# A change to a kernel

A Trainium2 kernel in raw Bass for eight cores. Each change is traced through the code before it is run; then its result is given, and at the end why.

## The inputs

From the reference program:

~~~python
kernel_name = 'mk_conv_seq_d4_conv_nchw192_r4_0d51c8'
~~~

The reference program's inputs, by name, type and shape, before any split over the cores:

~~~text
x: float32 [8, 48, 16, 16]
L0_conv_norm1_g: float32 [48]
L0_conv_norm1_b: float32 [48]
L0_conv_qkv_w: float32 [144, 48]
L0_conv_qkv_b: float32 [144]
L0_conv_proj_w: float32 [48, 48]
L0_conv_proj_b: float32 [48]
L0_conv_rpb_table: float32 [225, 6]
L0_conv_temperature: float32 [6, 1, 1]
L0_conv_norm2_g: float32 [48]
L0_conv_norm2_b: float32 [48]
L0_conv_fc1_w: float32 [192, 48]
L0_conv_fc1_b: float32 [192]
L0_conv_fc2_w: float32 [48, 192]
L0_conv_fc2_b: float32 [48]
L1_conv_gamma: float32 [48]
L1_conv_beta: float32 [48]
L1_conv_w_qkv: float32 [144, 48]
L1_conv_w_dw: float32 [144, 1, 3, 3]
L1_conv_b_dw: float32 [144]
L1_conv_w_proj: float32 [48, 48]
L1_conv_temperature: float32 [8, 1, 1]
L2_conv_x_proj_weight: float32 [4, 38, 48]
L2_conv_dt_projs_weight: float32 [4, 48, 6]
L2_conv_dt_projs_bias: float32 [4, 48]
L2_conv_A_logs: float32 [192, 16]
L2_conv_Ds: float32 [192]
L2_conv_ln_g: float32 [1, 48, 1, 1]
L2_conv_ln_b: float32 [1, 48, 1, 1]
L3_conv_norm1_g: float32 [48]
L3_conv_norm1_b: float32 [48]
L3_conv_w_sed: float32 [16, 48, 48]
L3_conv_proj_w: float32 [48, 48]
L3_conv_proj_b: float32 [48]
L3_conv_norm2_g: float32 [48]
L3_conv_norm2_b: float32 [48]
L3_conv_fc1_w: float32 [48, 192]
L3_conv_fc1_b: float32 [192]
L3_conv_fc2_w: float32 [192, 48]
L3_conv_fc2_b: float32 [48]
~~~

## The kernel

This version passes the check below. Parts that the changes do not touch are left out, as marked.

~~~python
from contextlib import ExitStack
import numpy as np
import concourse.bass as bass
import concourse.mybir as mybir
F32 = mybir.dt.float32
F32R = mybir.dt.float32r
BF16 = mybir.dt.bfloat16
I32 = mybir.dt.int32
ALU = mybir.AluOpType
ACT = mybir.ActivationFunctionType
AX = mybir.AxisListType
CORES = 8
C = 48
SIDE = 16
TOK = SIDE * SIDE
HT = TOK // 2
HB = 64
R = HB + C
# ... lines 19 to 21 left out
WT = WS * WS
# ... lines 23 to 43 left out
NST, RDT, KDIR = 16, 6, 4
DB = 8
EB = C // DB
CB = 2
NCB = EB // CB
NCHUNK = KDIR * NCB
POS = 16
NWIN = TOK // POS
# ... lines 52 to 77 left out
PLACE = {name: (g, *MAPS[g][0][name]) for g, parts in GROUPS.items() for name, _ in parts}
GAMMAS = ("a_g1", "a_g2", "b_g", "c_g", "d_g1", "d_g2")
def build(nc, drams, out):
    ctx = ExitStack()
    with ctx:
        def sb(name, shape, dt=F32):
            return ctx.enter_context(nc.sbuf_tensor(name, shape, dt))
# ... lines 85 to 88 left out
        half_rows = [slice(0, C), slice(HB, HB + C)]
        def w(name, rows=slice(0, R), part=0, n=None):
            g, at, size = PLACE[name]
            n = size if n is None else n
            return tiles[g][rows, at + part * n:at + (part + 1) * n]
# ... lines 94 to 127 left out
        low = sb("low", [128, H0, WT])
# ... lines 129 to 144 left out
        xp = sb("xp", [R, 2, PROWS * SIDE])
# ... lines 146 to 156 left out
        xb = sb("xb", [R, HT])
        xbt = sb("xbt", [R, HT])
        x_dup = sb("x_dup", [R, TOK])
        wdt = sb("wdt", [R, 2, 2, 128])
        wrep = sb("wrep", [R, 4 * KDIR, DB, NST])
        a_col = sb("a_col", [128, KDIR * EB])
        d_sum = sb("d_sum", [R, 1])
        skip = sb("skip", [R, 2 * HB])
# ... lines 165 to 172 stand in the diff
        drive = sb("drive", [128, NB, CB, TOK])
        state = sb("state", [128, NB, CB, TOK])
        weighed = sb("weighed", [128, NB, CB, TOK])
        xc = sb("xc", [R, HT])
        xn3 = sb("xn3", [R, POS, NWIN])
# ... lines 178 to 182 left out
        psum = ctx.enter_context(nc.psum_tensor("psum", [128, 8 * 512], F32))
        bank = [psum[:, i * 512:(i + 1) * 512] for i in range(8)]
        S = {name: sem(name) for name in (
            "first_in norm_in qk_in window_in conv_in step_in scan_in mix_in out_stored idle_set wqk_set a_w1_set d_w1_set centre_set "
            "cd_set fold_mm folded w2_folded biased_copied below_set xnb_set x2b_set x3b_set cent_copied halved_set tmask_set zeroed dropped_set wc_set wrep_set "
            "a_exp a_neg d_sum_set skip_set selr_set qk_mm v_mm qk_squared len_mm len_floor len_root len_root2 len_step qk_united "
            "qk_normed kx_even kx_odd v_copied score_mm biased_mm top_a8 top_cut top_b_first logit_set logit_less row_max "
            "prob_exp prob_T prob_Tc_dve prob_Tc_act av_mm av_rden av_normed o_T o_copied proj_mm x2_set fc1_mm gelu_set fc2_mm l0_out img_dve "
# ... lines 191 to 197 stand in the diff
        class Norm:
            def __init__(self, number, cent, var, width=HT):
                self.at, self.cent, self.var = number + 1, bank[cent][0:R, 0:width], bank[var][0:R, 0:width]
# ... lines 201 to 207 stand in the diff
        def norm_variance(pe, n):
            pe.wait_ge(N["sq"], n.at)
            pe.matmul(n.var, w("avg"), sq[:, n.n], start=True, stop=True).then_inc(N["var"], 1)
# ... lines 211 to 218 left out
        def norm_squares(dve, n, count):
# ... lines 220 to 222 left out
            dve.tensor_tensor(sq[:, n.n], n.cent, cent_sb[:, n.n], ALU.mult).then_inc(N["sq"], 1)
        def norm_vector(dve, n):
            dve.wait_ge(N["root"], n.at)
            dve.tensor_tensor(unit[:, n.n], n.cent, root[:, n.n], ALU.mult).then_inc(N["unit"], 1)
            dve.wait_ge(N["root2"], n.at)
            dve.scalar_tensor_tensor(out=step[:, n.n], in0=n.var, scalar=EPS, in1=root2[:, n.n],
                                     op0=ALU.add, op1=ALU.mult).then_inc(N["step"], 1)
            dve.wait_ge(N["step"], n.at)
            dve.wait_ge(N["unit"], n.at)
            dve.scalar_tensor_tensor(out=scaled[:, n.n], in0=step[:, n.n], scalar=-3.0, in1=unit[:, n.n],
                                     op0=ALU.add, op1=ALU.mult).then_inc(N["scaled"], 1)
            dve.wait_ge(N["scaled"], n.at)
        def norm_out(dve, n, dst, beta):
            norm_vector(dve, n)
            dve.tensor_scalar(dst, scaled[:, n.n], n.gamma, w(beta), ALU.mult, ALU.add).then_inc(N["out"], 1)
# ... lines 238 to 252 left out
        def place_image(half, copy, upper):
            dy, dx = ((1, 1), (1, -1)) [upper] if copy == 0 else ((1, 0), (0, 0))[upper]
            at = (half * WS + dy) * SIDE
            dst = xp[half_rows[upper], copy, at:at + HT].rearrange("p (r w) -> p r w", w=SIDE)
            src = scaled[half_rows[half], 0:HT].rearrange("p (r w) -> p r w", w=SIDE)
            return dst[:, :, max(dx, 0):SIDE + min(dx, 0)], src[:, :, max(-dx, 0):SIDE - max(dx, 0)]
# ... lines 259 to 279 left out
        S2_BANK, NPROB = (1, 2, 3, 5), 4
        NS2 = len(S2_BANK)
        AV1, LESS = 4, 0
# ... lines 283 to 302 stand in the diff
            return ap[:, half * HT:(half + 1) * HT]
        def turned(ap):
            return ap.rearrange("p (r w) -> p w r", w=SIDE)
        BC_BANK = 4
        def by_half(first, at=0):
            return psum[:, first * 512:(first + 2) * 512].rearrange("p (s n) -> p s n", s=2)[:, :, at:at + HT]
        def halves(ap):
# ... lines 310 to 321 stand in the diff
                weighed_i, state_i = halves(weighed_i), halves(state_i)
            return engine.tensor_tensor(weighed_i, state_i, c, ALU.mult)
        def weigh_states(engine, n, c):
            return engine.tensor_tensor(weighed[:, n % NB, :, :], state[:, n % NB, :, :], c.unsqueeze(1).to_broadcast([128, CB, TOK]), ALU.mult)
        def of_parity(src, z, by_column):
            return src.rearrange("p (w z h) -> p z w h", z=2, h=SIDE)[:, z] if by_column else src[:, z::2]
        def y_of_parity(z, by_column):
            y = bank[Y][z * HB:(z + 1) * HB, 0:HT]
            return y.rearrange("p (h w) -> p w h", h=SIDE) if by_column else y
        SIGNS = 7
        MIX_DVE, MIX_ACT, MIX_POOL = ((0, 0), (1, 0)), ((0, 1),), ((1, 1),)
        def place_mix(z, upper):
            dst = xn3[half_rows[upper], :, :].rearrange("p (a b z) n -> p z b a n", a=4, b=2)[:, 1 - z if upper else z]
            return dst, scaled[half_rows[z], 0:HT].rearrange("p (b a n) -> p b a n", b=2, a=4)
# ... lines 336 to 341 left out
        LESS_AT = (0, 1, 2, 3, 0)
        def max_parts(g):
            return [numbers(0)[:, :, slice(*LESS_HEADS[g]), i] for i in range(2)]
        def less_rows(g):
            return slice(LESS_HEADS[g][0] % HG1 * HB, ((LESS_HEADS[g][1] - 1) % HG1 + 1) * HB)
        def less_copy(g):
            rows, at = less_rows(g), LESS_AT[g] * 128
            return q_less[rows, LESS_HEADS[g][0] // HG1, :], bank[LESS][rows, at:at + 128].bitcast(BF16)
        def numbers(side):
            return wide[:, 0:4 * SIDE_AT].rearrange("p (m s h x) -> p m s h x", m=2, s=2, h=H1)[:, :, side, :, NPLACE:NPLACE + 2]
# ... lines 352 to 359 stand in the diff
        IMG_POOL = ((0, 1, 1), (1, 1, 1))
        block = ctx.enter_context(nc.Block())
        @block.sync
        def _(sync):
            for g in ("first", "norm", "qk", "window", "step", "conv", "scan", "mix"):
# ... lines 365 to 369 left out
        def _(pe):
            def keep_clock(products, free, quarters=4):
                for _ in range(products):
                    pe.matmul(bank[free][:, 0:quarters * 128], idle[:, :], idle[:, :].unsqueeze(1).to_broadcast([128, quarters, 128]), start=True, stop=True)
# ... lines 374 to 382 left out
            def shift(beta):
                return w(beta).to_broadcast([R, HT])
# ... lines 385 to 594 left out
            def step_sizes(pair, odd):
                for half in range(2):
                    rows = half_rows[half]
# ... lines 598 to 616 stand in the diff
            pe.wait_ge(S["xbt_set"], 1)
            step_sizes(0, 1)
# ... lines 619 to 648 stand in the diff
                    mm = pe.matmul(y_of_parity(z, d % 2), w("selc", all_rows, q * CB + i, HB), of_parity(weighed[:, n % NB, i, :], z, d % 2),
                                   start=False, stop=n == LAST and i == CB - 1)
                return mm
            def sum_states(n):
                pe.wait_ge(S["weighed_set"], n + 1)
# ... lines 654 to 689 stand in the diff
            keep_clock(1, DL_BANK[0])
            pe.wait_ge(S["weighed_first"], 1)
            sum_block(LAST - 1, 0)
            pe.wait_ge(S["last_weighed"], 1)
            sum_block(LAST, 0)
            pe.wait_ge(S["weighed_set"], LAST)
            sum_block(LAST - 1, 1).then_inc(S["y_mm"], 1)
            pe.wait_ge(S["last_weighed"], 2)
            sum_block(LAST, 1).then_inc(S["y_mm"], 1)
# ... lines 699 to 714 left out
            for to, half_weights in ((bank[5], lambda z: ident[0:R, z * HB:(z + 1) * HB]), (bank[6], lambda z: w("centre2", part=z, n=HB))):
# ... lines 716 to 722 left out
            for jp in SIGNED_ORDER:
                if jp < DVE_JP:
                    pe.wait_ge(S["signed_dve"], jp + 1)
                else:
                    pe.wait_ge(S["signed_pool"], jp - DVE_JP + 1)
# ... lines 728 to 749 left out
        def _(act):
# ... lines 751 to 810 left out
            for half, copy, upper in IMG_ACT:
                dst, src = place_image(half, copy, upper)
                act.activation(dst, src, ACT.Identity, scale=halved[half_rows[half], 2:3], bias=w("b_b", half_rows[half])).then_inc(S["img_act"], 1)
            act.preload_act_table_set("natural_log_exp_and_others")
            def place_high(m):
                act.wait_ge(S["high1"], m + 1)
                act.activation(skewed(m).rearrange("p s h (n d) -> p s h n d", d=D1),
                               by_head(chigh[:, m, :]).unsqueeze(3).to_broadcast([128, 2, H1, 3, D1]), ACT.Copy).then_inc(S["split1"], 1)
            def place_middle(m):
                act.wait_ge(S["res1"], m + 1)
                act.activation(placed(m, 0, QPLACE[1]), by_head(cres[:, m, :])[:, 0].unsqueeze(2).to_broadcast([128, H1, 2, D1]), ACT.Copy).then_inc(S["split2_q"], 1)
# ... lines 822 to 826 left out
            for m in range(2):
                act.activation(v1_cells(m, 0), bank[2 + m][:, 2 * C:QKV].rearrange("p (h d) -> p h d", d=D1), ACT.Copy).then_inc(S["v1_copied"], 1)
            act.wait_ge(S["spread_mm"], 1)
            act.activation(qk_st[:, 0, 1, :], spread(0, 1).bitcast(BF16), ACT.Copy).then_inc(S["spread_first"], 1)
            for hp in range(1, HP1):
                act.wait_ge(S["spread_mm"], hp + 1)
                act.activation(qk_st[:, hp, :, :].rearrange("p s n -> p (s n)"), bank[4 + hp][:, 0:TOK].bitcast(BF16), ACT.Copy).then_inc(S["spread_act"], 1)
            act.wait_ge(S["less_mm"], 1)
            act.activation(q_less[:, 0, :], bank[LESS][:, 0:128].bitcast(BF16), ACT.Copy).then_inc(S["less_first"], 1)
# ... lines 836 to 841 left out
            act.activation(av1[:, :], bank[AV1][:, 0:HT], ACT.Copy).then_inc(S["av1_copied"], 1)
# ... lines 843 to 845 left out
            for half in range(2):
                act.activation(x_dup[half_rows[0], half * HT:(half + 1) * HT], xb[half_rows[half], :], ACT.Copy).then_inc(S["xdup_act"], 1)
            def soft_plus(p):
                act.wait_ge(S["z_mm"], 2 * p + 2)
                act.wait_ge(S["dt_bias_set"], 1)
# ... lines 851 to 879 stand in the diff
                a.then_inc(S["decay_set"], 1)
            soft_plus(0)
# ... lines 882 to 900 stand in the diff
            act.wait_ge(S["zeroed"], NZERO)
            for z, upper in MIX_ACT:
                dst, src = place_mix(z, upper)
                act.activation(dst, src, ACT.Identity, scale=halved[half_rows[z], 4:5], bias=w("d_b1", half_rows[z])).then_inc(S["img_act"], 1)
# ... lines 905 to 914 left out
        def _(dve):
            dve.memset(idle[:, :], 0.0).then_inc(S["idle_set"], 1)
            dve.wait_ge(S["norm_in"], 16)
            dve.tensor_scalar(halved[:, :], w("gammas"), -0.5, None, ALU.mult).then_inc(S["halved_set"], 1)
            norm_out(dve, norm0, xn[:, :], "a_b1")
            dve.wait_ge(S["qk_in"], 16)
            dve.tensor_scalar(tmask[:, :], w("headmask"), w("a_temp"), 0.25, ALU.mult, ALU.mult).then_inc(S["tmask_set"], 1)
# ... lines 922 to 924 left out
            def unite(i):
                t = KEYS_FIRST[i]
                dve.wait_ge(S["len_root"], i + 1)
                dve.tensor_tensor(qk_unit[:, own_cols(t)], bank[2 + 4 * t][0:R, 0:HT], qk_root[:, own_cols(t)], ALU.mult).then_inc(S["qk_united"], 1)
            def step_of_length(i):
# ... lines 930 to 932 left out
                dve.tensor_tensor(qk_step[:, own_cols(t)], qk_len[:, own_cols(t)], qk_root2[:, own_cols(t)], ALU.mult).then_inc(S["len_step"], 1)
            def unit_length(i):
# ... lines 935 to 937 left out
                dve.scalar_tensor_tensor(out=qk_n[:, own_cols(t)], in0=qk_step[:, own_cols(t)], scalar=-3.0, in1=qk_unit[:, own_cols(t)],
                                         op0=ALU.add, op1=ALU.mult).then_inc(S["qk_normed"], 1)
# ... lines 940 to 1000 left out
            dve.tensor_copy(selr[:, :], w("selr")).then_inc(S["selr_set"], 1)
# ... lines 1002 to 1020 left out
            for half, copy, upper in IMG_DVE:
                dst, src = place_image(half, copy, upper)
# ... lines 1023 to 1028 left out
            def split_middle(m):
                dve.wait_ge(S["res1"], m + 1)
                dve.tensor_copy(placed(m, 1, KPLACE[1]), by_head(cres[:, m, :])[:, 1].unsqueeze(2).to_broadcast([128, H1, 2, D1])).then_inc(S["split2_k"], 1)
            def split_low(m):
# ... lines 1033 to 1036 left out
                dve.tensor_tensor(placed(m, 1, KPLACE[2])[:, :, 0, :], rest[:, 1], placed(m, 1, KPLACE[1])[:, :, 0, :], ALU.subtract).then_inc(S["split3"], 1)
# ... lines 1038 to 1062 left out
            dve.tensor_tensor(on1[:, :], av1[0:R, :], rden1[:, :], ALU.mult).then_inc(S["normed1"], 1)
            dve.wait_ge(S["proj1_mm"], 1)
            dve.wait_ge(S["l0_out"], 1)
            dve.tensor_tensor(xb[:, :], bank[7][0:R, 0:HT], xa[:, :], ALU.add).then_inc(S["l1_out"], 1)
            dve.tensor_tensor(xbt[:, :].rearrange("p (w r) -> p w r", w=SIDE), turned(bank[7][0:R, 0:HT]), turned(xa[:, :]), ALU.add).then_inc(S["xbt_set"], 1)
            up, down = half_rows
            dve.wait_ge(S["delta_set"], 1)
# ... lines 1070 to 1120 stand in the diff
                weigh_block(dve, LAST, i, by_half(BC_BANK, HT)).then_inc(S["last_weighed"], 1)
            norm_vector(dve, norm2)
            dve.wait_ge(S["cd_set"], 1)
            dve.tensor_scalar(xc[:, :], scaled[:, 0:HT], norm2.gamma, cd_shift[:, 0:1], ALU.mult, ALU.add).then_inc(N["out"], 1)
            norm_vector(dve, norm3)
            dve.wait_ge(S["mix_in"], 16)
            for z, upper in MIX_DVE:
                dst, src = place_mix(z, upper)
                dve.tensor_scalar(dst, src, halved[half_rows[z], 4:5], w("d_b1", half_rows[z]), ALU.mult, ALU.add).then_inc(S["img_dve"], 1)
# ... lines 1130 to 1133 left out
            for jp in range(DVE_JP):
                dve.tensor_tensor(signed[:, jp, :, :], xn3[:, :, :], bank[SIGNS][0:R, jp * POS:(jp + 1) * POS].unsqueeze(2).to_broadcast([R, POS, NWIN]),
                                  ALU.mult).then_inc(S["signed_dve"], 1)
# ... lines 1137 to 1144 left out
        def _(pool):
            for i, (dst, value) in enumerate(FILLS):
                if i:
                    pool.wait_ge(S["zeroed"], i)
                pool.memset(dst, value).then_inc(S["zeroed"], 1)
# ... lines 1150 to 1152 left out
            pool.tensor_scalar(low[:, :, :], heads(w("a_rpb", all_rows)), 1.0, -TOPK_DROP, ALU.mult, ALU.add).then_inc(S["dropped_set"], 1)
            pool.wait_ge(S["conv_in"], 16)
            pool.tensor_tensor(wt[:, :], w("b_wqkv"), w("b_temp"), ALU.mult).then_inc(S["wc_set"], 1)
            pool.wait_ge(S["wc_set"], 1)
            pool.tensor_tensor(bias_t[:, :], w("b_bias", slice(0, 1)), w("b_temp", slice(0, 1)), ALU.mult).then_inc(S["wc_set"], 1)
            pool.wait_ge(S["wc_set"], 2)
            pool.tensor_tensor(wc[:, :, :], w("b_wdw").rearrange("p (t n) -> p t n", t=NTP), wt[:, :].unsqueeze(1).to_broadcast([R, NTP, QKV]),
                               ALU.mult).then_inc(S["wc_set"], 1)
# ... lines 1161 to 1164 left out
            pool.tensor_copy(wrep[:, :, :, :], w("c_wbc").rearrange("p (d n) -> p d n", n=NST).unsqueeze(2)
                             .to_broadcast([R, 4 * KDIR, DB, NST])).then_inc(S["wrep_set"], 1)
# ... lines 1167 to 1175 left out
            for half, copy, upper in IMG_POOL:
                dst, src = place_image(half, copy, upper)
                if half:
                    pool.wait_ge(S["img_pool"], half)
                pool.tensor_scalar(dst, src, halved[half_rows[half], 2:3], w("b_b", half_rows[half]), ALU.mult, ALU.add).then_inc(S["img_pool"], 1)
            pool.wait_ge(S["img_pool"], 2)
            pool.wait_ge(S["spread_mm"], HP1)
            for g, of in enumerate(LESS_HEADS):
                mine = nmx1[:, :, slice(*of)]
# ... lines 1185 to 1191 left out
                pool.tensor_tensor(max_parts(g)[1], mine, max_parts(g)[0], ALU.subtract).then_inc(S["mx_mid"], 1)
            pool.wait_ge(S["mx_mid"], len(LESS_HEADS))
            pool.wait_ge(S["l1_out"], 1)
            for half in range(2):
                if half:
# ... lines 1197 to 1248 stand in the diff
                    weigh_block(pool, n, 0, c).then_inc(S["weighed_first"], 1)
                    pool.wait_ge(S["weighed_first"], 1)
                    weigh_block(pool, n, 1, c).then_inc(S["weighed_set"], 1)
            pool.wait_ge(S["weighed_set"], LAST)
            pool.wait_ge(S["mix_in"], 16)
            pool.wait_ge(N["scaled"], 5)
            for i, (z, upper) in enumerate(MIX_POOL):
                if i:
                    pool.wait_ge(S["img_pool"], len(IMG_POOL) + i)
                dst, src = place_mix(z, upper)
                pool.tensor_scalar(dst, src, halved[half_rows[z], 4:5], w("d_b1", half_rows[z]), ALU.mult, ALU.add).then_inc(S["img_pool"], 1)
# ... lines 1260 to 1262 left out
            for jp in range(DVE_JP, JP):
                pool.tensor_tensor(signed[:, jp, :, :], xn3[:, :, :], w("sign", part=jp, n=POS).unsqueeze(2).to_broadcast([R, POS, NWIN]),
                                   ALU.mult).then_inc(S["signed_pool"], 1)
def _cd_sign_table(n):
# ... lines 1267 to 1271 left out
    def mult(a, b):
# ... lines 1273 to 1279 left out
def _layouts(v):
# ... lines 1281 to 1285 left out
        for half in range(2):
            put(name)[half * HB:half * HB + C] = np.reshape(value, (C, n))
    def matrix(name, value):
        for half in range(2):
# ... lines 1290 to 1307 left out
    for half in range(2):
# ... lines 1309 to 1311 left out
        for to in (0, HB):
# ... lines 1313 to 1329 left out
        for half in range(2):
# ... lines 1331 to 1339 left out
        for half in range(2):
            put(name)[ONE, half * HB:half * HB + C] = qkvb[t * C:(t + 1) * C]
    column("a_temp", np.repeat(a["temperature"].reshape(H0), D0))
    for half in range(2):
# ... lines 1344 to 1349 left out
    for half in range(2):
# ... lines 1351 to 1360 left out
    for half in range(2):
        rows = slice(half * HB, half * HB + C)
        put("b_wqkv")[rows] = b["w_qkv"].T
        for part, taps in enumerate(TAP_PARTS):
# ... lines 1365 to 1372 left out
        for half in range(2):
# ... lines 1374 to 1378 left out
    for half in range(2):
        for which in range(2):
# ... lines 1381 to 1386 left out
        for half in range(2):
# ... lines 1388 to 1393 left out
def kernel(**inputs):
# ... lines 1395 to 1403 left out
    _, at, n = PLACE["x"]
# ... lines 1405 to 1407 left out
        for half in range(2):
# ... lines 1409 to 1411 left out
    halves = np.stack([r["out"] for r in results])
    y = np.stack([halves[:, 0:C], halves[:, HB:HB + C]], axis=2).reshape(CORES, C, 4, 4, 4, 4)
    return np.ascontiguousarray(y.transpose(0, 1, 4, 2, 5, 3)).reshape(CORES, C, SIDE, SIDE)
~~~

## The check

Each version is built for the chip and then run in the instruction-level simulator with its race detector on. The run must end, and the outputs must be finite and agree with the reference within bounds. A version can fail by a data race, a semaphore race, a deadlock, NaN or inf, wrong values, a read of memory that it has not written, or a refusal by the build. The simulator fills memory that was never written with NaN and refuses most reads of bytes that still belong to an earlier tile.

## Change 1, to the kernel above

~~~diff
--- before.py
+++ after.py
@@ -165,8 +165,8 @@
         selr = sb("selr", [R, EB * 128], F32R)
         delta = sb("delta", [R, 2, TOK])
         du = sb("du", [R, 2, TOK])
-        dl_hl = sb("dl_hl", [R, KDIR, TOK], F32R)
-        du_hl = sb("du_hl", [R, KDIR, TOK], F32R)
+        dl_hl = sb("dl_hl", [R, 2, KDIR // 2, TOK], F32R)
+        du_hl = sb("du_hl", [R, 2, KDIR // 2, TOK], F32R)
         rep = sb("rep", [128, KDIR, 2, TOK])
         NB = 4
         assert CB == 2
@@ -191,7 +191,7 @@
             "img_act img_pool ident_b_set k_ones conv_mm high1 split1 res1 split2_q split2_k split3 spread_mm "
             "spread_first spread_act spread_dve v1_copied s1_mm s1_max mx_hi mx_mid less_mm less_first less_copied s2_mm exp1 av1_mm v1_zeroed v1_ones "
             "av1_copied sums_mm rden1_set normed1 proj1_mm l1_out wd_mm wd_set z_mm xbt_set xdup_act xdup_pool bc_mm b_first c_first bc_copied delta_set du_set "
-            "dl_hi dl_lo_first dl_lo du_hi_first du_hi du_lo_first du_lo dl_rep du_rep dt_bias_set decay_set drive_set state_set weighed_set weighed_first last_weighed y_mm dl_hi_first dl_rep_first b_mm state_first decay_first signed_dve signed_pool "
+            "dl_hi dl_lo du_hi du_lo dl_rep du_rep dt_bias_set decay_set drive_set drive_copied drive_pool state_set weighed_set weighed_first last_weighed y_mm dl_rep_first du_rep_first b_mm state_first decay_first signed_dve signed_pool "
             "signs_set sed_mm sed_gelu out_set "
         ).split()}
         N = {n: sem(f"norm_{n}") for n in "cent sq var root root2 unit step scaled out".split()}
@@ -201,7 +201,7 @@
                 self.n = slice(0, width)
                 self.gamma = halved[:, number:number + 1]
                 self.centred = (S["y_mm"], NCHUNK) if number == 3 else (N["cent"], number + (number < 3))
-        Y, DL_BANK, DU_BANK = 1, (2, 3, 6), (7, 0)
+        Y, DL_BANK, DU_BANK = 1, (3, 2, 6), (7, 0)
         NDL = len(DL_BANK)
         norm0, norm0b, norm1 = Norm(0, 0, 1), Norm(1, 0, 1), Norm(2, 0, 1)
         norm2, norm3, norm3b = Norm(3, Y, 0), Norm(4, 2, 3), Norm(5, 6, 7)
@@ -283,20 +283,35 @@
         def v1_cells(m, ones):
             first, width, n = ((0, HB + D1, D1), (C, HB + 1, 1))[ones]
             return v1[:, m, first:first + H1 * width].rearrange("p (h x) -> p h x", x=width)[:, :, 0:n]
-        TURN = (0, 1, 3, 2)
+        TURN = ((0, 1), (3, 2))
+        NPAIR = NCHUNK // 2
         def chunk(n):
-            return TURN[n // NCB], n % NCB
+            pair, second = n // 2, n % 2
+            return TURN[pair // NCB][second], pair % NCB
         LAST = NCHUNK - 1
+        POOL_DRIVES = (3, 9)
+        def drive_done(n):
+            if n in POOL_DRIVES:
+                return S["drive_pool"], POOL_DRIVES.index(n) + 1
+            return S["drive_set"], CB + n - sum(k < n for k in POOL_DRIVES)
+        def drive_free(n):
+            if n in POOL_DRIVES:
+                return S["drive_copied"], POOL_DRIVES.index(n) + 1
+            return drive_done(n)
         def decay_at(n):
             return bank[DL_BANK[n % NDL]]
         def decay_block(n, i):
             return (bank[DL_BANK[2]] if n == 0 and i == 0 else decay_at(n))[:, i * TOK:(i + 1) * TOK]
-        def drive_block(i):
-            return bank[DU_BANK[i]][:, i * TOK:(i + 1) * TOK]
+        def drive_at(n):
+            return bank[DU_BANK[n % 2]]
+        def drive_block(n, i):
+            if n == 0 and i == 1:
+                return bank[Y][:, HT:HT + TOK]
+            return drive_at(n)[:, i * TOK:(i + 1) * TOK]
         def restart_column(n):
-            return TOK - (n // NCB >= 2)
-        def moving_steps(d):
-            return slice(1, TOK) if d < 2 else slice(0, TOK - 1)
+            return TOK - (n // 2 >= NCB)
+        def moving_steps(phase):
+            return slice(0, TOK - 1) if phase else slice(1, TOK)
         def along(ap, half, by_column):
             if by_column:
                 return ap.rearrange("p (w h) -> p w h", w=SIDE)[:, :, half * WS:(half + 1) * WS]
@@ -310,12 +325,16 @@
             return ap.rearrange("p (s n) -> p s n", s=2)
         def column_major(ap):
             return ap.rearrange("p (s w h) -> p w s h", s=2, w=SIDE)
-        def copied_bc(engine_copy, turn, which):
-            d = TURN[turn]
+        def bc_at(d, which):
+            return d % 2 * TOK + which * HT
+        def copied_bc(engine_copy, d, which):
             if d % 2:
                 dst = rep[:, d, which, :].rearrange("p (w s h) -> p s w h", s=2, w=SIDE)
-                return engine_copy(dst, by_half(BC_BANK, which * HT).rearrange("p s (w h) -> p s w h", w=SIDE))
-            return engine_copy(halves(rep[:, d, which, :]), by_half(BC_BANK, which * HT))
+                return engine_copy(dst, by_half(BC_BANK, bc_at(d, which)).rearrange("p s (w h) -> p s w h", w=SIDE))
+            return engine_copy(halves(rep[:, d, which, :]), by_half(BC_BANK, bc_at(d, which)))
+        def drive_in(engine, n):
+            of = drive[:, n % NB, :, :] if n in POOL_DRIVES else drive_at(n).rearrange("p (i n) -> p i n", i=CB)
+            return engine.tensor_tensor(drive[:, n % NB, :, :], of, rep[:, chunk(n)[0], 0, :].unsqueeze(1).to_broadcast([128, CB, TOK]), ALU.mult)
         def weigh_block(engine, n, i, c):
             weighed_i, state_i = weighed[:, n % NB, i, :], state[:, n % NB, i, :]
             if n == LAST:
@@ -352,8 +371,8 @@
         FILLS = (
             (vj[:, :, :, :, 2 * D0:AVW], 0.0), (vj[0:HB, :, :, :, 2 * D0], 1.0), (vj[HB:128, :, :, :, 2 * D0 + 1], 1.0),
             (on0[:, :], 0.0), (xp[:, :, :], 0.0), (wide[:, :], 0.0), (one_row[:, :], 1.0), (on1[:, :], 0.0),
-            (dl_hl[32:64, :, :].bitcast(F32), 0.0), (du_hl[32:64, :, :].bitcast(F32), 0.0), (xn3[32:64, :, :], 0.0),
-            (x_dup[32:64, :], 0.0), (dl_hl[:, 0:2, 0:1].bitcast(F32), 0.0), (dl_hl[:, 2:4, TOK - 1:TOK].bitcast(F32), 0.0))
+            (xn3[32:64, :, :], 0.0), (x_dup[32:64, :], 0.0),
+            (dl_hl[:, :, 0, 0:1].bitcast(F32), 0.0), (dl_hl[:, :, 1, TOK - 1:TOK].bitcast(F32), 0.0))
         NZERO = len(FILLS)
         IMG_DVE = ((0, 0, 0), (0, 0, 1), (1, 0, 0), (1, 0, 1))
         IMG_ACT = ((0, 1, 0), (1, 1, 0))
@@ -598,19 +617,12 @@
                     mm = pe.matmul(bank[2 * pair + half][odd * HB:(odd + 1) * HB, 0:HT], wdt[rows, half, pair, odd * HB:(odd + 1) * HB],
                                    (xb, xbt)[odd][rows, :], start=True, stop=True)
                 mm.then_inc(S["z_mm"], 1)
-            def replicate_bc(turn, parts=(0, 1)):
-                d = TURN[turn]
-                if turn == 1:
-                    pe.wait_ge(S["b_first"], 1)
-                    pe.wait_ge(S["c_first"], 1)
-                elif turn:
-                    pe.wait_ge(S["bc_copied"], turn - 1)
-                for which in parts:
-                    for half in range(2):
-                        rows = half_rows[half]
-                        mm = pe.matmul(bank[BC_BANK + half][:, which * HT:(which + 1) * HT],
-                                       wrep[rows, (2 * half + which) * KDIR + d, :, :].rearrange("p a n -> p (a n)"), (xb, xbt)[d % 2][rows, :], start=True, stop=True)
-                mm.then_inc(S["bc_mm" if 1 in parts else "b_mm"], 1)
+            def replicate_bc(d, which):
+                for half in range(2):
+                    rows = half_rows[half]
+                    mm = pe.matmul(bank[BC_BANK + half][:, bc_at(d, which):bc_at(d, which) + HT],
+                                   wrep[rows, (2 * half + which) * KDIR + d, :, :].rearrange("p a n -> p (a n)"), (xb, xbt)[d % 2][rows, :], start=True, stop=True)
+                return mm
             keep_clock(2, 6)
             pe.wait_ge(S["l1_out"], 1)
             step_sizes(0, 0)
@@ -619,30 +631,39 @@
             step_sizes(1, 0)
             step_sizes(1, 1)
             pe.wait_ge(S["wrep_set"], 1)
-            replicate_bc(0, (0,))
+            replicate_bc(0, 0).then_inc(S["b_mm"], 1)
+            replicate_bc(1, 0).then_inc(S["b_mm"], 1)
             keep_clock(1, 6)
+            def in_order(d, ap):
+                return column_major(ap) if d % 2 else ap
             def replicate_first(which, i):
-                src, to = ((delta, decay_block(0, i)), (du, drive_block(i)))[which]
-                return pe.matmul(to, w("selr", half_rows[0], i, 128), src[half_rows[0], 0, :], start=True, stop=True)
-            def replicate(n):
-                d, q = chunk(n)
-                for which in range(2):
-                    if n == 1:
-                        pe.wait_ge(S[("dl_lo_first", "du_lo_first")[which]], 1)
-                    elif q == 0:
-                        pe.wait_ge(S[("dl_lo", "du_lo")[which]], n // NCB)
-                    if which:
-                        pe.wait_ge(S["drive_set"], max(n, CB))
-                    elif n == NDL - 1:
-                        pe.wait_ge(S["state_first"], 1)
-                    elif n >= NDL:
-                        pe.wait_ge(S["state_set"], n - NDL + 1)
-                    to = bank[DU_BANK[n % 2]] if which else decay_at(n)
-                    steps_of = (dl_hl, du_hl)[which][:, d, :]
-                    for i in range(CB):
-                        e = q * CB + i
-                        mm = pe.matmul(to[:, i * TOK:(i + 1) * TOK], selr[:, e * 128:(e + 1) * 128], column_major(steps_of) if d % 2 else steps_of, start=True, stop=True)
-                    mm.then_inc(S[("dl_rep", "du_rep")[which]], 1)
+                for n in range(2):
+                    d, _ = chunk(n)
+                    src, to = ((delta, decay_block), (du, drive_block))[which]
+                    mm = pe.matmul(to(n, i), w("selr", half_rows[d % 2], i, 128), in_order(d, src[half_rows[d % 2], 0, :]), start=True, stop=True)
+                return mm
+            def replicate_pair(pair, which):
+                phase, q = pair // NCB, pair % NCB
+                for i in range(CB):
+                    e = q * CB + i
+                    for low in range(2):
+                        for n in (2 * pair, 2 * pair + 1):
+                            d, _ = chunk(n)
+                            rows = half_rows[d % 2]
+                            mm = pe.matmul((decay_at, drive_at)[which](n)[:, i * TOK:(i + 1) * TOK], selr[rows, e * 128:(e + 1) * 128],
+                                           in_order(d, (dl_hl, du_hl)[which][rows, low, phase, :]), start=low == 0, stop=low == 1)
+                return mm
+            def replicate_decays(pair):
+                if pair % NCB < 2:
+                    pe.wait_ge(S["dl_lo"], pair // NCB + 1)
+                pe.wait_ge(S["state_set"], 2 * pair + 1 - NDL + 1)
+                replicate_pair(pair, 0).then_inc(S["dl_rep"], 1)
+            def replicate_drives(pair):
+                if pair % NCB < 2:
+                    pe.wait_ge(S["du_lo"], pair // NCB + 1)
+                pe.wait_ge(*drive_free(2 * pair - 2))
+                pe.wait_ge(*drive_free(2 * pair - 1))
+                replicate_pair(pair, 1).then_inc(S["du_rep"], 1)
             def sum_block(n, i):
                 d, q = chunk(n)
                 for z in range(2):
@@ -654,36 +675,42 @@
                 for i in range(CB):
                     mm = sum_block(n, i)
                 mm.then_inc(S["y_mm"], 1)
-            pe.wait_ge(S["delta_set"], 1)
+            pe.wait_ge(S["delta_set"], 2)
             replicate_first(0, 0).then_inc(S["dl_rep_first"], 1)
             pe.wait_ge(S["du_set"], 1)
-            replicate_first(1, 0).then_inc(S["du_rep"], 1)
-            replicate_first(1, 1).then_inc(S["du_rep"], 1)
-            pe.wait_ge(S["delta_set"], 2)
-            replicate_first(0, 1).then_inc(S["dl_rep"], 1)
+            replicate_first(1, 0).then_inc(S["du_rep_first"], 1)
+            replicate_first(1, 1).then_inc(S["du_rep_first"], 1)
+            replicate_first(0, 1).then_inc(S["dl_rep_first"], 1)
             def keep_clock_beside_y():
                 pe.matmul(bank[Y][:, HT:512], idle[:, :], idle[:, :].unsqueeze(1).to_broadcast([128, 3, 128]), start=False, stop=False)
-            pe.wait_ge(S["selr_set"], 1)
-            replicate(1)
-            pe.wait_ge(S["b_first"], 1)
-            replicate_bc(0, (1,))
+            pe.wait_ge(S["b_first"], 2)
+            replicate_bc(0, 1).then_inc(S["bc_mm"], 1)
+            replicate_bc(1, 1).then_inc(S["bc_mm"], 1)
             pe.wait_ge(S["skip_set"], 1)
+            pe.wait_ge(*drive_done(0))
             for z in range(2):
                 for half in range(2):
                     own = slice(half * HT // 2, (half + 1) * HT // 2)
                     pe.matmul(bank[Y][z * HB:(z + 1) * HB, own], skip[:, half * HB:(half + 1) * HB], xb[:, z::2], start=half == 0, stop=False)
             keep_clock_beside_y()
-            replicate(2)
+            pe.wait_ge(S["selr_set"], 1)
+            replicate_decays(1)
             keep_clock_beside_y()
-            replicate_bc(1)
-            for n in range(1, LAST):
-                if n + 2 < NCHUNK:
-                    replicate(n + 2)
-                    keep_clock_beside_y()
-                if n in (3, 6):
-                    replicate_bc(n // 3 + 1)
-                if n >= 2:
-                    sum_states(n - 2)
+            replicate_drives(1)
+            pe.wait_ge(S["c_first"], 2)
+            for d in TURN[1]:
+                for which in range(2):
+                    mm = replicate_bc(d, which)
+                mm.then_inc(S["bc_mm"], 1)
+            keep_clock_beside_y()
+            for pair in range(2, NPAIR):
+                replicate_drives(pair)
+                keep_clock_beside_y()
+                replicate_decays(pair)
+                keep_clock_beside_y()
+                sum_states(2 * pair - 4)
+                sum_states(2 * pair - 3)
+            sum_states(LAST - 3)
             pe.wait_ge(S["state_set"], LAST - 1)
             keep_clock(2, DL_BANK[0])
             sum_states(LAST - 2)
@@ -851,29 +878,30 @@
                 act.activation(halves(delta[:, p, :]), by_half(2 * p)[0:R], ACT.Softplus, bias=dt_bias[:, p:p + 1]).then_inc(S["delta_set"], 1)
             def act_copy(dst, src):
                 return act.activation(dst, src, ACT.Copy)
-            def copy_bc(turn):
-                act.wait_ge(S["bc_mm"], turn + 1)
-                if TURN[turn] % 2:
-                    copied_bc(act_copy, turn, 1)
-                    copied_bc(act_copy, turn, 0).then_inc(S["bc_copied"], 1)
+            def copy_bc(d):
+                if d % 2:
+                    copied_bc(act_copy, d, 1)
+                    copied_bc(act_copy, d, 0).then_inc(S["bc_copied"], 1)
                 else:
                     both = psum[:, BC_BANK * 512:(BC_BANK + 2) * 512].rearrange("p (s x) -> p s x", s=2)[:, :, 0:TOK]
-                    act_copy(rep[:, TURN[turn], :, :].rearrange("p w (s n) -> p w s n", s=2), both.rearrange("p s (w n) -> p w s n", w=2)).then_inc(S["bc_copied"], 1)
-            def upper_bits(d):
-                rows, steps = half_rows[d % 2], moving_steps(d)
-                act.wait_ge(S["delta_set"], d // 2 + 1)
-                act.activation(dl_hl[rows, d, steps], delta[rows, d // 2, steps], ACT.Copy).then_inc(S["dl_hi"], 1)
-                act.wait_ge(S["du_set"], d // 2 + 1)
-                act.activation(du_hl[rows, d, :], du[rows, d // 2, :], ACT.Copy).then_inc(S["du_hi"], 1)
+                    act_copy(rep[:, d, :, :].rearrange("p w (s n) -> p w s n", s=2), both.rearrange("p s (w n) -> p w s n", w=2)).then_inc(S["bc_copied"], 1)
+            def copy_drive(n):
+                if n not in POOL_DRIVES:
+                    return
+                act.wait_ge(S["du_rep"], n // 2)
+                if n >= NB:
+                    act.wait_ge(S["state_set"], n - NB + 1)
+                act_copy(drive[:, n % NB, :, :].rearrange("p i n -> p (i n)"), drive_at(n)).then_inc(S["drive_copied"], 1)
             def decays(n):
                 d, q = chunk(n)
-                if n:
-                    act.wait_ge(S["dl_rep"], n + 1)
+                if n >= 2:
+                    act.wait_ge(S["dl_rep"], n // 2)
                 at = restart_column(n)
                 for i, part in enumerate((slice(0, min(at, TOK)), slice(max(at + 1 - TOK, 0), TOK))):
+                    if n < 2:
+                        part = slice(0, TOK)
+                        act.wait_ge(S["dl_rep_first"], max(i, n) + 1)
                     e = d * EB + q * CB + i
-                    if n == 0:
-                        act.wait_ge(S[("dl_rep_first", "dl_rep")[i]], 1)
                     a = act.activation(decay_block(n, i)[:, part], decay_block(n, i)[:, part], ACT.Exp, scale=a_col[:, e:e + 1])
                     if n == 0 and i == 0:
                         a.then_inc(S["decay_first"], 1)
@@ -882,19 +910,30 @@
             soft_plus(1)
             act.preload_act_table_set("natural_log_exp_and_others")
             act.wait_ge(S["a_neg"], 1)
-            for n in range(NCHUNK):
+            decays(0)
+            decays(1)
+            act.wait_ge(S["bc_mm"], 2)
+            for d in TURN[0]:
+                copied_bc(act_copy, d, 1).then_inc(S["c_first"], 1)
+            decays(2)
+            copy_drive(3)
+            decays(3)
+            act.activation(dl_hl[:, 0, 1, moving_steps(1)], delta[:, 1, moving_steps(1)], ACT.Copy).then_inc(S["dl_hi"], 1)
+            act.wait_ge(S["du_set"], 2)
+            act.activation(du_hl[:, 0, 1, :], du[:, 1, :], ACT.Copy).then_inc(S["du_hi"], 1)
+            act.wait_ge(S["bc_mm"], KDIR)
+            copy_bc(TURN[1][0])
+            decays(4)
+            decays(5)
+            copy_bc(TURN[1][1])
+            for n in range(6, NCHUNK):
+                if n % 2 == 0:
+                    copy_drive(n + 1)
                 decays(n)
-                if n == 1:
-                    act.wait_ge(S["bc_mm"], 1)
-                    copied_bc(act_copy, 0, 1).then_inc(S["c_first"], 1)
-                if n in (3, 5):
-                    upper_bits(TURN[{3: 2, 5: 3}[n]])
-                elif n in (2, 4, 7):
-                    copy_bc(n // 3 + 1)
             act.preload_act_table(ACT.Abs_reciprocal_sqrt)
             norm_scalar(act, norm2)
             act.wait_ge(S["mix_in"], 16)
-            act.wait_ge(S["drive_set"], NCHUNK + CB - 1)
+            act.wait_ge(*drive_done(LAST - 1))
             act.activation(bank[SIGNS][0:R, 0:JP * POS], w("sign"), ACT.Copy).then_inc(S["signs_set"], 1)
             norm_scalar(act, norm3)
             act.wait_ge(N["scaled"], 5)
@@ -1070,51 +1109,55 @@
             dve.wait_ge(S["xdup_pool"], 2)
             dve.wait_ge(S["xdup_act"], 2)
             dve.tensor_tensor(du[:, 0, :], x_dup[:, :], delta[:, 0, :], ALU.mult).then_inc(S["du_set"], 1)
-            dve.wait_ge(S["b_mm"], 1)
-            copied_bc(dve.tensor_copy, 0, 0).then_inc(S["b_first"], 1)
-            dve.wait_ge(S["du_set"], 1)
-            dve.tensor_copy(du_hl[up, 0, :], du[up, 0, :]).then_inc(S["du_hi_first"], 1)
-            def drive_in(n):
+            dve.wait_ge(S["b_mm"], 2)
+            for d in TURN[0]:
+                copied_bc(dve.tensor_copy, d, 0).then_inc(S["b_first"], 1)
+            def drive_next(n):
                 d, q = chunk(n)
-                if q == 0:
-                    turn = n // NCB
-                    dve.wait_ge(S["bc_copied" if turn else "b_first"], max(turn, 1))
-                dve.wait_ge(S["du_rep"], n + CB)
+                if n // 2 == NCB:
+                    dve.wait_ge(S["bc_copied"], n % 2 + 1)
+                dve.wait_ge(S["du_rep"], n // 2)
                 if n >= NB:
                     dve.wait_ge(S["state_set"], n - NB + 1)
-                dve.tensor_tensor(drive[:, n % NB, :, :], bank[DU_BANK[n % 2]][:, :].rearrange("p (i n) -> p i n", i=CB),
-                                  rep[:, d, 0, :].unsqueeze(1).to_broadcast([128, CB, TOK]), ALU.mult).then_inc(S["drive_set"], 1)
+                drive_in(dve, n).then_inc(S["drive_set"], 1)
             def scan_block(n, i, way):
                 return dve.tensor_tensor_scan(state[:, n % NB, i, ::way], decay_block(n, i)[:, ::way], drive[:, n % NB, i, ::way], 0.0, ALU.mult, ALU.add)
             def scan(n):
                 d, q = chunk(n)
                 way = -1 if d >= 2 else 1
                 dve.wait_ge(S["decay_set"], n + 1)
-                dve.wait_ge(S["drive_set"], n + CB)
+                dve.wait_ge(*drive_done(n))
                 if n >= NB:
                     dve.wait_ge(S["weighed_set"], n - NB + 1)
                 flat = [t[:, n % NB, :, :].rearrange("p i n -> p (i n)")[:, ::way] for t in (state, drive)]
                 dve.tensor_tensor_scan(flat[0], decay_at(n)[:, 0:CB * TOK][:, ::way], flat[1], 0.0, ALU.mult, ALU.add).then_inc(S["state_set"], 1)
+            up, down = half_rows
             dve.wait_ge(S["b_first"], 1)
             for i in range(CB):
-                dve.wait_ge(S["du_rep"], i + 1)
-                dve.tensor_tensor(drive[:, 0, i, :], drive_block(i), rep[:, 0, 0, :], ALU.mult).then_inc(S["drive_set"], 1)
-            for i in range(CB):
+                dve.wait_ge(S["du_rep_first"], i + 1)
+                dve.tensor_tensor(drive[:, 0, i, :], drive_block(0, i), rep[:, 0, 0, :], ALU.mult).then_inc(S["drive_set"], 1)
                 dve.wait_ge(S[("decay_first", "decay_set")[i]], 1)
                 dve.wait_ge(S["drive_set"], i + 1)
                 scan_block(0, i, 1).then_inc(S[("state_first", "state_set")[i]], 1)
-            for n in (1, 2):
-                drive_in(n)
+            dve.wait_ge(S["b_first"], 2)
+            drive_in(dve, 1).then_inc(S["drive_set"], 1)
+            dve.wait_ge(S["decay_set"], 2)
+            dve.wait_ge(*drive_done(1))
+            scan_block(1, 0, 1).then_inc(S["state_first"], 1)
+            scan_block(1, 1, 1).then_inc(S["state_set"], 1)
+            for n in range(2, NCHUNK, 2):
+                for k in (n, n + 1):
+                    if k not in POOL_DRIVES:
+                        drive_next(k)
                 scan(n)
-            drive_in(3)
-            for n in range(3, LAST):
-                drive_in(n + 1)
-                scan(n)
+                if n + 1 < LAST:
+                    scan(n + 1)
             dve.wait_ge(S["decay_set"], NCHUNK)
-            dve.wait_ge(S["drive_set"], NCHUNK + CB - 1)
+            dve.wait_ge(*drive_done(LAST))
             dve.wait_ge(S["weighed_set"], NCHUNK - NB)
             dve.wait_ge(S["y_mm"], NCHUNK - NB)
             dve.wait_ge(S["bc_mm"], KDIR)
+            dve.wait_ge(S["bc_copied"], 2)
             for i in range(CB):
                 scan_block(LAST, i, -1).then_inc(S["state_set"], 1)
                 dve.wait_ge(S["state_set"], NCHUNK + i)
@@ -1197,52 +1240,45 @@
                     pool.wait_ge(S["xdup_pool"], 1)
                 pool.tensor_copy(x_dup[half_rows[1], half * HT:(half + 1) * HT].rearrange("p (w r) -> p w r", w=SIDE), turned(xb[half_rows[half], :])).then_inc(S["xdup_pool"], 1)
             pool.wait_ge(S["xdup_pool"], 2)
-            def lower_bits(turn):
-                d = TURN[turn]
-                rows, other, steps = half_rows[d % 2], half_rows[1 - d % 2], moving_steps(d)
-                if turn == 1:
-                    pool.wait_ge(S["dl_hi_first"], 2)
-                else:
-                    pool.wait_ge(S["dl_hi"], turn - 1)
-                pool.tensor_tensor(dl_hl[other, d, steps], delta[rows, d // 2, steps], dl_hl[rows, d, steps].bitcast(F32), ALU.subtract).then_inc(S["dl_lo"], 1)
-                pool.wait_ge(S["dl_lo"], turn)
-                if turn == 1:
-                    pool.wait_ge(S["du_hi_first"], 2)
-                else:
-                    pool.wait_ge(S["du_hi"], turn - 1)
-                pool.tensor_tensor(du_hl[other, d, :], du[rows, d // 2, :], du_hl[rows, d, :].bitcast(F32), ALU.subtract).then_inc(S["du_lo"], 1)
-            up, down = half_rows
-            steps = moving_steps(0)
+            def lower_bits(phase):
+                steps = moving_steps(phase)
+                pool.wait_ge(S["dl_hi"], phase + 1)
+                pool.tensor_tensor(dl_hl[:, 1, phase, steps], delta[:, phase, steps], dl_hl[:, 0, phase, steps].bitcast(F32), ALU.subtract).then_inc(S["dl_lo"], 1)
+                pool.wait_ge(S["dl_lo"], phase + 1)
+                pool.wait_ge(S["du_hi"], phase + 1)
+                pool.tensor_tensor(du_hl[:, 1, phase, :], du[:, phase, :], du_hl[:, 0, phase, :].bitcast(F32), ALU.subtract).then_inc(S["du_lo"], 1)
+                pool.wait_ge(S["du_lo"], phase + 1)
             pool.wait_ge(S["delta_set"], 1)
-            pool.tensor_copy(dl_hl[up, 0, steps], delta[up, 0, steps]).then_inc(S["dl_hi_first"], 1)
-            pool.wait_ge(S["dl_hi_first"], 1)
-            pool.tensor_tensor(dl_hl[down, 0, steps], delta[up, 0, steps], dl_hl[up, 0, steps].bitcast(F32), ALU.subtract).then_inc(S["dl_lo_first"], 1)
-            pool.wait_ge(S["dl_lo_first"], 1)
-            pool.wait_ge(S["du_hi_first"], 1)
-            pool.tensor_tensor(du_hl[down, 0, :], du[up, 0, :], du_hl[up, 0, :].bitcast(F32), ALU.subtract).then_inc(S["du_lo_first"], 1)
-            pool.wait_ge(S["du_lo_first"], 1)
-            pool.tensor_copy(dl_hl[down, 1, moving_steps(1)], delta[down, 0, moving_steps(1)]).then_inc(S["dl_hi_first"], 1)
-            pool.wait_ge(S["dl_hi_first"], 2)
-            pool.tensor_copy(du_hl[down, 1, :], du[down, 0, :]).then_inc(S["du_hi_first"], 1)
-            lower_bits(1)
-            pool.wait_ge(S["du_lo"], 1)
+            pool.tensor_copy(dl_hl[:, 0, 0, moving_steps(0)], delta[:, 0, moving_steps(0)]).then_inc(S["dl_hi"], 1)
+            pool.wait_ge(S["dl_hi"], 1)
+            pool.wait_ge(S["du_set"], 1)
+            pool.tensor_copy(du_hl[:, 0, 0, :], du[:, 0, :]).then_inc(S["du_hi"], 1)
+            lower_bits(0)
             pool.wait_ge(S["delta_set"], 2)
             pool.wait_ge(S["xdup_act"], 2)
             pool.tensor_tensor(du[:, 1, :], x_dup[:, :], delta[:, 1, :], ALU.mult).then_inc(S["du_set"], 1)
             pool.wait_ge(S["du_set"], 2)
             for n in range(LAST):
-                if n in (2, 5):
-                    turn = n // NCB + 2
+                if n + 2 in POOL_DRIVES:
                     pool.wait_ge(S["weighed_set"], n)
-                    lower_bits(turn)
-                    pool.wait_ge(S["du_lo"], turn)
+                    if (n + 2) // 2 == NCB:
+                        pool.wait_ge(S["bc_copied"], n % 2 + 1)
+                    pool.wait_ge(S["b_first"], 2)
+                    pool.wait_ge(*drive_free(n + 2))
+                    drive_in(pool, n + 2).then_inc(S["drive_pool"], 1)
+                    pool.wait_ge(*drive_done(n + 2))
+                if n == 2:
+                    pool.wait_ge(S["weighed_set"], n)
+                    lower_bits(1)
                 pool.wait_ge(S["state_set"], n + 1)
-                if n % NCB == 0:
-                    turn = n // NCB
-                    pool.wait_ge(S["bc_copied" if turn else "c_first"], max(turn, 1))
+                d, _ = chunk(n)
+                if n // 2 < NCB:
+                    pool.wait_ge(S["c_first"], d + 1)
+                else:
+                    pool.wait_ge(S["bc_copied"], n % 2 + 1)
                 if n >= NB:
                     pool.wait_ge(S["y_mm"], n - NB + 1)
-                c = rep[:, TURN[n // NCB], 1, :]
+                c = rep[:, d, 1, :]
                 if n < LAST - 1:
                     weigh_states(pool, n, c).then_inc(S["weighed_set"], 1)
                 else:
~~~

### Trace

**Step 1, the diff in order.**
- `dl_hl`, `du_hl`: shape [R, KDIR, TOK] becomes [R, 2, 2, TOK], same bytes.
- Semaphores: the four `*_first` split names go; `drive_copied`, `drive_pool` and `du_rep_first` come.
- `DL_BANK` (2,3,6) becomes (3,2,6).
- `TURN`/`chunk`: two directions interleave. `POOL_DRIVES = (3, 9)`, `drive_done`, `drive_free`, `drive_at`, `drive_block` (bank Y for one block).
- `bc_at`, `copied_bc`, `drive_in`; `FILLS` falls from 14 to 12.
- PE: `replicate_bc`, `replicate_first`, `replicate_pair`, new loop by pair.
- ACT: `copy_bc`, `copy_drive`, `decays`, new order. DVE: `drive_next`, new order. Pool: `lower_bits(phase)`, two drives.

**Step 2, chunk table.** With NCB = 3, chunks 0..11 are (d,q) = (0,0)(1,0)(0,1)(1,1)(0,2)(1,2)(3,0)(2,0)(3,1)(2,1)(3,2)(2,2). Scan direction flips at chunk 6. `restart_column` gives 256 below 6 and 255 after, which agrees with `way` and with the two `dl_hl` fills (column 0 for phase 0, 255 for phase 1). Chunks 0 and 1 come from unzeroed `delta`, so is the restart lost there? Both are scanned block by block from 0.0, and `if n < 2: part = slice(0, TOK)` exponentiates all columns. The state is right.

**Step 3, layout and uninitialised bytes.** The removed fills zeroed rows 32:64 of the split buffers. Who reads rows 48:64 now? The PE takes only `selr[rows...]` and `half_rows[d % 2]`, so nobody multiplies them. The copies over all R rows read `delta` and `du` there: `step_sizes` writes 64 output rows per half, softplus writes R rows, and `x_dup[32:64]` keeps its fill. Those bytes exist. Both halves of `selr` are needed; the old full-height product used hi in one half and lo in the other with the same columns, so both halves hold the selection.

**Step 4, first replication and banks.** PE waits `delta_set` 2, so softplus has left banks 0..3.
- Decays: block (0,0) bank 6, (1,0) bank 2, (0,1) bank 3 high half, (1,1) bank 2 high half.
- Drives: (0,0) bank 7, (1,0) bank 0, (0,1) bank 1 columns 128:384, (1,1) bank 0 high half.

Products from rows 0:48 and 64:112 alternate. The Trainium skill's PSUM page says writes from different row tiles of one tiling mode into one bank × quadrant at the same time collide. Here each adjacent pair goes to different banks, and in `replicate_pair` the even and odd chunk always have distinct banks, each with one row half. When a bank later changes row half, a wait on its reader lies between. No collision.

Bank Y is then restarted by the skip product. `pe.wait_ge(*drive_done(0))` is `drive_set` ≥ 2, both drive blocks of chunk 0 consumed. The skip product's start clears the bits on both partition halves, so the following `keep_clock_beside_y` overwrites columns 128:512 with zero. Sound.

**Step 5, first scans.** DVE does drive (0,0), waits `decay_first`, scans, then repeats for i = 1. ACT `decays(0)` waits `dl_rep_first` 1 and 2; `decays(1)` waits 2. ACT and DVE sit in different banks: scan (0,0) in 6 while ACT uses 3, scan (0,1) in 3 while ACT uses 2, and chunk 1 waits `decay_set` 2. PE needs nothing from these before issuing all eight products, so there is no cycle.

**Step 6, B and C.** `bc_at` puts d = 0/2 at 0:256 and d = 1/3 at 256:512 of banks 4 and 5. PE writes B (`b_mm` 2), DVE copies (`b_first` 2), PE writes C (`bc_mm` 2), ACT copies (`c_first` 2), PE writes d = 3 then d = 2 (`bc_mm` 4), and ACT copies only after 4. One engine at a time uses the banks. The last chunk has d = 2, and `by_half(BC_BANK, HT)` reads 128:256, which is C of d = 2. Nothing printed overwrites it before then, and DVE waits `bc_copied` 2 before reading beside ACT.

**Step 7, drive counts.** `drive_set` goes 2, 3, 4 for chunks 0, 1, 2; chunks 4..8 give 5..9; 10 gives 10; 11 gives 11. `drive_done(11)` = 2 + 11 − 2 = 11. `drive_done(10)` = 10, which frees bank 7 (even chunks) for `signs_set`. The reduced ACT wait is enough, since chunk 11 uses bank 0.

**Step 8, decay reuse.** Pair p writes chunks 2p and 2p+1 after `state_set` ≥ 2p−1. Pair 1: banks 6 and 3, need chunk 0, `state_set` 1. Block (0,0) signals only `state_first`; is bank 6 covered? The same skill page calls the VectorE queue strict FIFO, and block (0,1) comes after it. Pair 2: banks 2, 6 need chunks 1, 2: `state_set` 3. Pair 5: banks 2, 6 need chunks 7, 8: `state_set` 9. `keep_clock(2, DL_BANK[0])` now fills bank 3, last used by chunk 9, after `state_set` 10. All agree.

**Step 9, Pool drives.** Chunk 3: ACT waits `du_rep` 1, copies bank 0 to slot 3, `drive_copied` 1. Pool at n = 1 multiplies in place after `b_first` 2, and DVE scan 3 waits `drive_pool` 1. PE rewrites bank 0 after `drive_copied` 1. Pool touches only SBUF.

Chunk 9: ACT waits `du_rep` 4 and `state_set` 6, so slot 1 is free. Pool at n = 7 skips the `bc_copied` wait because 9//2 = 4. Does rep[:, 2, 0] stand? `du_rep` 4 follows `drive_free(7)`, `drive_set` 8, and DVE's `drive_next(7)` waited `bc_copied` 2. Ordered through that chain.

**Step 10, semaphores with two incrementers.** `dl_hi` is raised by Pool, then ACT. ACT's raise lies after `decays(2)`, hence after `dl_rep` 1, hence `dl_lo` 1, hence Pool's raise. `du_hi` is alike. `du_set` by DVE precedes Pool's, which waited for 1. ACT now reads `delta[:, 1]` with no `delta_set` wait of its own; `dl_rep_first`, raised after PE's `delta_set` 2 wait, closes it.

**Step 11, deadlock, by pair.**
- Pair 2 sums 0 and 1, giving `y_mm` 2; Pool n = 4 needs 1.
- Pair 3 needs `du_lo` 2, from Pool at n = 2, after ACT's splits that follow `decays(3)`; nothing there waits on pair 3.
- Pair 4 needs `drive_set` 8; DVE reaches `drive_next(7)` after scan 5 (`weighed_set` 2) and `bc_copied` 2.
- Pool n = 7 waits `drive_copied` 2, which needs only pair 4's drives.
- Pair 5 needs `state_set` 9; scan 8 needs `weighed_set` 5, and Pool n = 4 needs `y_mm` 1.
- Sums end with 8, 9, then 10 and 11: `y_mm` 12 = NCHUNK.

No cycle appears.

**Step 12, remaining.** Literal `zeroed` counts may stand in left-out lines; that cannot be judged. Removed semaphore names have no printed use left. F32R products with 48 rows from row 64 keep weight and moving rows equal and start at an allowed position. Two-part accumulation opens and closes per block before the next start in that bank.

**Step 13, forecast.** No fault was found. The riskiest new access is drive block (0,1) lodged in bank Y, closed by `pe.wait_ge(*drive_done(0))`. The version is expected to pass; the residual risk is in unseen lines and builder rules for the half-height F32R products.

Verdict before the run: it passes the check (chance of passing: 85 in 100).

### Result

The version passed the check. It also gave the right result on a Trainium2 chip.

## Why change 1 passed

A near version failed with a data race:

~~~text
PsumBankConflict: PSUM bank conflict (core 0): DVE READ(psum) and the earlier PE WRITE(psum) both use PSUM bank 4, partitions 0-31, and nothing orders them: the earlier instruction is PE instruction #246 and engine DVE is only synchronized with PE instructions through #245.
Prior Instruction I-411 :  PE Matmult out=[dt.float32@psum_set+2304:[[4096, 128], [1, 128]]] in=[dt.float32@xbt_set:[[128, 48], [1, 128]], dt.float32@wrep_set+128:[[2048, 48], [1, 128]]] start_tensor_calc=True stop_tensor_calc=True tile_size=(64, 128) tile_position=(0, 0) 
[cut]
~~~

From that version to this one:

~~~diff
--- before.py
+++ after.py
@@ -913,6 +913,6 @@
             decays(0)
             decays(1)
+            act.wait_ge(S["bc_mm"], 2)
             for d in TURN[0]:
-                act.wait_ge(S["bc_mm"], d + 1)
                 copied_bc(act_copy, d, 1).then_inc(S["c_first"], 1)
             decays(2)
@@ -1110,6 +1110,6 @@
             dve.wait_ge(S["xdup_act"], 2)
             dve.tensor_tensor(du[:, 0, :], x_dup[:, :], delta[:, 0, :], ALU.mult).then_inc(S["du_set"], 1)
+            dve.wait_ge(S["b_mm"], 2)
             for d in TURN[0]:
-                dve.wait_ge(S["b_mm"], d + 1)
                 copied_bc(dve.tensor_copy, d, 0).then_inc(S["b_first"], 1)
             def drive_next(n):
~~~

The easiest place to break is the shared pair of banks 4 and 5. `bc_at` puts B of direction 0 at columns 0:128 and B of direction 1 at 256:384 of the same two banks. Disjoint columns give no safety: the Trainium skill's PSUM page says two engines on one bank × quadrant collide, even at different addresses.

`dve.wait_ge(S["b_mm"], 2)` keeps it right. Both `replicate_bc(d, 0)` calls are complete before DVE reads either bank, and PE waits for `b_first` 2 before it writes C.

The near version waited for `b_mm` ≥ `d + 1`. At d = 0 that released DVE after the first pair of matmuls, #245, while #246 was still unordered. The message names #246: output at 2304, which is 2048 + 256, so bank 4 column 256, with `xbt` and `wrep` offset 128, the B product of direction 1, half 0. The reading DVE instruction is cut, but the only DVE read of bank 4 between the waits for `b_mm` 1 and `b_mm` 2 is the copy of direction 0's B.

The ACT hunk has the same shape: C of direction 0 could be read at `bc_mm` 1 while PE was still writing C of direction 1 into banks 4 and 5. `act.wait_ge(S["bc_mm"], 2)` removes that. Whether ACT's wait would fail by itself was not run. The deciding rule is in the skill page and in the message.

The trace in hindsight. The forecast was right. Step 6 decided it: it walks "PE writes B (b_mm 2), DVE copies (b_first 2)" and the same for C, so one engine at a time uses banks 4 and 5.

Step 11 is false in "which needs only pair 4's drives": `copy_drive(9)` also waits for `state_set` 9 − 4 + 1 = 6, and follows `decays(7)`. No cycle results.

Step 13 calls drive block (0,1) in bank Y the riskiest access; the near run broke at bank 4.

Step 12 left the literal `zeroed` counts open, and step 13 the builder rules for the half-height F32R products; the pass settles both, and the chip run gave the right result. Step 3 infers `selr`'s content from the old full-height product, because the layout lines are left out.

To carry over. When two products are packed into different columns of one PSUM bank and quadrant, check that the reader of the first waits for each of the producer's writes there that does not itself wait for that reader, not just for its own product's count.
